# Softmax denominators taken as two pairwise key sums: fixed probability buffers, accumulating DMAs, ones-matmuls and the reuse of the MB bank

A Trainium2 kernel in raw Bass, reviewed for correctness before it was run.

## The reference

~~~python
import numpy as np
import jax
import jax.numpy as jnp
def _softmax(x, axis=-1):
    return jax.nn.softmax(x, axis=axis)
def _gelu(x):
    return jax.nn.gelu(x, approximate=True)
def _silu(x):
    return jax.nn.silu(x)
def _sigmoid(x):
    return jax.nn.sigmoid(x)
def _layernorm(x, axis=-1, eps=1e-05):
    m = jnp.mean(x, axis=axis, keepdims=True)
    v = jnp.var(x, axis=axis, keepdims=True)
    return (x - m) / jnp.sqrt(v + eps)
def _scatter_add(tgt, idx, src, axis=0):
    return tgt.at[idx].add(src)
def _segment_sum(src, seg, n):
    return jax.ops.segment_sum(src, seg, n)
kernel_name = 'mk_cond_resid_d1_seqx_r2_f433bc'
def setup_inputs(seed: int=0):
    np.random.seed(seed)
    _w = jnp.asarray
    def _rec_inputs():
        import jax
        import jax.numpy as jnp
        _rk = jax.random.key(seed)
        x = 7.22e-05 + 1 * jax.random.normal(jax.random.fold_in(_rk, 1), (16, 512, 512), jnp.float32)
        _lenS = 512 - jax.random.randint(jax.random.fold_in(_rk, 7), (16,), 0, max(1, 512 // 4) + 1, jnp.int32)
        _lenS2 = 512 - jax.random.randint(jax.random.fold_in(_rk, 8), (16,), 0, max(1, 512 // 4) + 1, jnp.int32)
        cond_1024 = 0.00782532 + 1.00527 * jax.random.normal(jax.random.fold_in(_rk, 11), (16, 512), jnp.float32)
        return (x, cond_1024)
    x, cond_1024 = _rec_inputs()
    def _L0_cond_setup():
        import jax, jax.numpy as jnp
        import numpy as np
        EPS = 1e-06
        HEADS = 16
        def _layernorm(x, weight=None):
            mu = jnp.mean(x, axis=-1, keepdims=True)
            var = jnp.var(x, axis=-1, keepdims=True)
            y = (x - mu) / jnp.sqrt(var + EPS)
            return y if weight is None else y * weight
        def _apply_rope(x, position):
            e = x.shape[-1]
            t = x.shape[-2]
            x_rope, x_pass = (x[..., :e // 2], x[..., e // 2:])
            xr = x_rope.reshape(*x_rope.shape[:-1], -1, 2)
            pos = position[:t].reshape(1, 1, t, -1, 2)
            cos, sin = (pos[..., 0], pos[..., 1])
            x0, x1 = (xr[..., 0], xr[..., 1])
            rot = jnp.stack([x0 * cos - x1 * sin, x1 * cos + x0 * sin], axis=-1)
            rot = rot.reshape(*rot.shape[:-2], -1)
            return jnp.concatenate([rot.astype(x.dtype), x_pass], axis=-1)
        key = jax.random.key(seed)
        ks = jax.random.split(key, 8)
        B, T, D, TD = (8, 512, 512, 512)
        e = D // HEADS
        s = 0.02
        return {'x': jax.random.normal(ks[0], (B, T, D), jnp.float32), 'time': jax.random.normal(ks[1], (B, 1, TD), jnp.float32), 'position': jax.random.normal(ks[2], (T, e // 4, 2), jnp.float32), 'mod_w': jax.random.normal(ks[3], (TD, 3 * D), jnp.float32) * s, 'mod_b': jax.random.normal(ks[4], (3 * D,), jnp.float32) * s, 'w_qkv': jax.random.normal(ks[5], (D, 3 * D), jnp.float32) * s, 'w_out': jax.random.normal(ks[6], (D, D), jnp.float32) * s, 'q_norm_w': jnp.ones((e,), jnp.float32), 'k_norm_w': jnp.ones((e,), jnp.float32)}
    _L0_cond_all = _L0_cond_setup()
    _L0_cond_in = {k: v for k, v in _L0_cond_all.items() if k in ('position', 'mod_w', 'mod_b', 'w_qkv', 'w_out', 'q_norm_w', 'k_norm_w')}
    del _L0_cond_all
    return {'x': x, 'cond_1024': cond_1024, 'L0_cond_position': _L0_cond_in['position'], 'L0_cond_mod_w': _L0_cond_in['mod_w'], 'L0_cond_mod_b': _L0_cond_in['mod_b'], 'L0_cond_w_qkv': _L0_cond_in['w_qkv'], 'L0_cond_w_out': _L0_cond_in['w_out'], 'L0_cond_q_norm_w': _L0_cond_in['q_norm_w'], 'L0_cond_k_norm_w': _L0_cond_in['k_norm_w']}
def reference(x, cond_1024, L0_cond_position, L0_cond_mod_w, L0_cond_mod_b, L0_cond_w_qkv, L0_cond_w_out, L0_cond_q_norm_w, L0_cond_k_norm_w):
    import jax
    import jax.numpy as jnp
    def _L0_cond_ref(x, time, position, mod_w, mod_b, w_qkv, w_out, q_norm_w, k_norm_w):
        import jax, jax.numpy as jnp
        import numpy as np
        EPS = 1e-06
        HEADS = 16
        def _layernorm(x, weight=None):
            mu = jnp.mean(x, axis=-1, keepdims=True)
            var = jnp.var(x, axis=-1, keepdims=True)
            y = (x - mu) / jnp.sqrt(var + EPS)
            return y if weight is None else y * weight
        def _apply_rope(x, position):
            e = x.shape[-1]
            t = x.shape[-2]
            x_rope, x_pass = (x[..., :e // 2], x[..., e // 2:])
            xr = x_rope.reshape(*x_rope.shape[:-1], -1, 2)
            pos = position[:t].reshape(1, 1, t, -1, 2)
            cos, sin = (pos[..., 0], pos[..., 1])
            x0, x1 = (xr[..., 0], xr[..., 1])
            rot = jnp.stack([x0 * cos - x1 * sin, x1 * cos + x0 * sin], axis=-1)
            rot = rot.reshape(*rot.shape[:-2], -1)
            return jnp.concatenate([rot.astype(x.dtype), x_pass], axis=-1)
        B, T, D = x.shape
        H = HEADS
        e = D // H
        h = _layernorm(x)
        mod = jax.nn.silu(time) @ mod_w + mod_b
        shift, scale, gate = jnp.split(mod, 3, axis=-1)
        h = h * (scale + 1.0) + shift
        qkv = (h @ w_qkv).reshape(B, T, 3, H, e).transpose(2, 0, 3, 1, 4)
        q, k, v = (qkv[0], qkv[1], qkv[2])
        q = _apply_rope(_layernorm(q, q_norm_w), position)
        k = _apply_rope(_layernorm(k, k_norm_w), position)
        scores = jnp.einsum('bhqe,bhke->bhqk', q, k) / jnp.sqrt(jnp.asarray(e, q.dtype))
        attn = jax.nn.softmax(scores, axis=-1)
        o = jnp.einsum('bhqk,bhke->bhqe', attn, v)
        o = o.transpose(0, 2, 1, 3).reshape(B, T, D)
        return o @ w_out * gate
    x = x + _L0_cond_ref(x, cond_1024[:, None, :], L0_cond_position, L0_cond_mod_w, L0_cond_mod_b, L0_cond_w_qkv, L0_cond_w_out, L0_cond_q_norm_w, L0_cond_k_norm_w)
    return x
_drawn_inputs = setup_inputs
def setup_inputs(seed=0):
    import zlib
    import numpy as np
    out = dict(_drawn_inputs(seed))
    spreads = {'L0_cond_q_norm_w': (1.0, 0.6), 'L0_cond_k_norm_w': (1.0, 0.6)}
    factors = {'cond_1024': 2.747,
     'L0_cond_position': 4.199,
     'L0_cond_mod_w': 2.69,
     'L0_cond_mod_b': 8.0,
     'L0_cond_w_qkv': 2.695,
     'L0_cond_w_out': 2.688}
    for name, (base, spread) in spreads.items():
        noise = np.random.default_rng([zlib.crc32(name.encode()), seed]).standard_normal(out[name].shape)
        drawn = base * np.exp(spread * noise) if base else spread * noise
        out[name] = jnp.asarray(drawn.astype(out[name].dtype))
    for name, factor in factors.items():
        out[name] = (out[name] * factor).astype(out[name].dtype)
    return out
~~~

## The kernel before

This version passed the check below.

Parts that the change does not touch are left out, as marked.

~~~python
from contextlib import ExitStack
import concourse.bass as bass
from concourse import mybir
ALU = mybir.AluOpType
ACT = mybir.ActivationFunctionType
AX = mybir.AxisListType
F32 = mybir.dt.float32
F32R = mybir.dt.float32r
P = 128
NEWTON = 4
def cond_attention_kernel(nc, x, cond, position, mod_w, mod_b, w_qkv, w_out, q_norm_w, k_norm_w, out):
    NB, T, D = x.shape
    E = q_norm_w.shape[0]
    H = D // E
    TT = T // P
    DT = D // P
    HG = P // E
    NG = H // HG
    R = E // 2
    PAIRS = R // 2
    EPS = 1e-6
    SCALE = float(E) ** -0.5
    NT = NB * TT
    NS = NB * NG
    assert TT == 4 and DT == 4 and HG == 4 and NG == 4 and NT == NS
    LAST = NS - 1
    mod_rows = nc.dram_tensor("mod_rows", (NB, 3 * D), F32, kind="Internal").ap()
    x_t = x.rearrange("b (t p) d -> b t p d", p=P)
    out_t = out.rearrange("b (t p) d -> b t p d", p=P)
    def tile(n):
        return 0 <= n < NT
    def group(g):
        return 0 <= g < NS
    def sum_buffer(g):
        return 2 * (g % 2)
    def probs_buffer(g, t):
        return 1 if t % 2 else (sum_buffer(g) if t == 0 else 2 - sum_buffer(g))
    def raw_count(n, j):
        return 1 + n + 2 * j if n < 2 else 2 * n + j + 1
    with ExitStack() as ctx:
        def sb(name, shape, dt=F32):
            return ctx.enter_context(nc.sbuf_tensor(name, shape, dt))
        def sem(name):
            return ctx.enter_context(nc.semaphore(name))
        wqkv_hi = sb("wqkv_hi", [P, DT, 3 * D], F32R)
        wqkv_lo = sb("wqkv_lo", [P, DT, 3 * D], F32R)
# ... lines 47 to 82 left out
        SA = ctx.enter_context(nc.psum_tensor("SA", [P, 2, 512], F32))
        SM = ctx.enter_context(nc.psum_tensor("SM", [P, 2, 512], F32))
        MB = ctx.enter_context(nc.psum_tensor("MB", [P, 2, 512], F32))
        O = ctx.enter_context(nc.psum_tensor("O", [P, 512], F32))
        Y = ctx.enter_context(nc.psum_tensor("Y", [P, 512], F32))
        ld_mod = [sem("ld_shift"), sem("ld_scale"), sem("ld_mgate")]
        ld_w = [sem("ld_wq"), sem("ld_wk"), sem("ld_wv")]
        ld_modb = [sem("ld_b_shift"), sem("ld_b_scale"), sem("ld_b_gate")]
        ld_wout, ld_cond, ld_tables = sem("ld_wout"), sem("ld_cond"), sem("ld_tables")
        ld_x = [sem("ld_x0"), sem("ld_x1")]
        ld_first = [sem("ld_f0"), sem("ld_f1"), sem("ld_f2"), sem("ld_f3")]
        ld_res, st_y, ld_gate, ld_ss, ld_last = (
            sem("ld_res"), sem("st_y"), sem("ld_gate"), sem("ld_ss"), sem("ld_last"))
        st_mod, st_gate = sem("st_mod"), sem("st_gate")
        first_added, second_added, third_added = sem("first_added"), sem("second_added"), sem("third_added")
        xT_done, q_done, k_done, v_done, y_done = (
            sem("xT_done"), sem("q_done"), sem("k_done"), sem("v_done"), sem("y_done"))
        qkT_done, qm_done, cT_done, s_done, pv_step, ones_done = (
            sem("qkT_done"), sem("qm_done"), sem("cT_done"), sem("s_done"), sem("pv_step"), sem("ones_done"))
        siluT_done, mod_partial, mod_first, mod_product = (
            sem("siluT_done"), sem("mod_partial"), sem("mod_first"), sem("mod_product"))
        h_hi, squared, raw_out, v_out, o_out, qk_high = (
            sem("h_hi"), sem("squared"), sem("raw_out"), sem("v_out"), sem("o_out"), sem("qk_high"))
        cT_out, s_exp, sum_ln, sum_ready = sem("cT_out"), sem("s_exp"), sem("sum_ln"), sem("sum_ready")
        root_ln, root_guess, first_ln, first_guess = (
            sem("root_ln"), sem("root_guess"), sem("first_ln"), sem("first_guess"))
        w_high = [sem("wq_high"), sem("wk_high"), sem("wv_high")]
        cond_exp, mod_out, gate_out, wout_high = sem("cond_exp"), sem("mod_out"), sem("gate_out"), sem("wout_high")
        x_stats, ss_done, newton_step, x_norm, qk_norm = (
            sem("x_stats"), sem("ss_done"), sem("newton_step"), sem("x_norm"), sem("qk_norm"))
        x_scaled, h_lo, qk_low, max_out, o_scaled, y_gated = (
            sem("x_scaled"), sem("h_lo"), sem("qk_low"), sem("max_out"), sem("o_scaled"), sem("y_gated"))
        o_high, o_low, last_high, last_low, wout_low = (
            sem("o_high"), sem("o_low"), sem("last_high"), sem("last_low"), sem("wout_low"))
        ident_ready, silu_step, silu_ready, siluT_ready, sel_step, parts_out = (
            sem("ident_ready"), sem("silu_step"), sem("silu_ready"), sem("siluT_ready"), sem("sel_step"),
            sem("parts_out"))
        w_step, table_step, tables_ready, stats_set, last_added = (
            sem("w_step"), sem("table_step"), sem("tables_ready"), sem("stats_set"), sem("last_added"))
        w_centred = [sem("wq_centred"), sem("wk_centred")]
        first_stat, first_step = sem("first_stat"), sem("first_step")
        w_low = [sem("wq_low"), sem("wk_low"), sem("wv_low")]
# ... lines 125 to 149 left out
        def x_buffers(n):
            if n < 2:
                return tuple(a[:, 1, n, :].rearrange("p (c t) -> p c t", c=DT) for a in (qk_hi, qk_lo))
            return hT_hi[:, n % 2], hT_lo[:, n % 2]
        def head_rows(i):
            return slice(E * i, E * (i + 1))
        def qm_bank(i):
# ... lines 157 to 161 left out
        def _(sp):
# ... lines 163 to 186 left out
            def load_x(n):
                sp.wait_ge(xT_done, n - 3 if n < TT + 2 else n - 1)
                sp.dma_start(xin[:, n % 2, :], x_t[n // TT, n % TT]).then_inc(ld_x[n % 2], 16)
            def load_gate(b):
# ... lines 191 to 229 left out
            store(NT - 5)
            sp.wait_ge(qkT_done, 2 * NS)
            for t in range(TT):
                sp.dma_start(last_res[t], x_t[NB - 1, t]).then_inc(ld_last, 16)
# ... lines 234 to 239 left out
        def _(pe):
            def transpose_x(n):
# ... lines 242 to 245 left out
                if n - 6 >= 0:
                    pe.wait_ge(s_exp, 2 * (TT * (n - 6) + 1) + 2)
                for k in range(DT):
                    mm = pe.transpose(SA[:, 1, k * P:(k + 1) * P], x_rows(n)[:, k * P:(k + 1) * P], ident[:])
                mm.then_inc(xT_done, 1)
            def project(n, j, bank):
                x_hi, x_lo = x_buffers(n)
                cols = slice(j * D, (j + 1) * D)
# ... lines 254 to 263 left out
                for k in range(DT):
                    mm = pe.matmul(bank, x_hi[:, k, :], wqkv_lo[:, k, cols], start=False, stop=(k == DT - 1))
                mm.then_inc((q_done, k_done, v_done)[j], 1)
            def project_out(n, bank, first, last):
                for m in range(first, last):
                    g, (o, w) = m // 3, ((o_hi, wout_hi), (o_hi, wout_lo), (o_lo, wout_hi))[m % 3]
                    mm = pe.matmul(bank, o[:, g, :], w[:, g, :], start=(m == 0), stop=(m == 11))
                if last == 12:
                    mm.then_inc(y_done, 1)
            def project_last(t, first, last):
                bank = last_banks[t]
# ... lines 275 to 278 left out
                if last == NG:
                    mm.then_inc(y_done, 1)
            def transpose_qk(g, j):
                b, i = g // NG, g % NG
# ... lines 283 to 286 left out
                elif j == 0:
                    pe.wait_ge(max_out, 2 * TT * g)
                for t in range(TT):
                    mm = pe.transpose(MB[:, j, t * P:(t + 1) * P], rows[:, b % 2, t, j, i * P:(i + 1) * P], ident[:])
                mm.then_inc(qkT_done, 1)
            def scores_by_query(g, t):
                n = TT * g + t
                if t == 0:
                    pe.wait_ge(qk_low, 2 * g + 2)
                    if g == 0:
                        pe.wait_ge(mod_out, 4)
                if t == 1 and g >= 2:
                    pe.wait_ge(sum_ln, g - 1)
                if n > 0:
                    pe.wait_ge(max_out, 2 * n)
                if g > 0:
                    pe.wait_ge(s_exp, 2 * (n - TT) + 1)
                cols = slice(t * P, (t + 1) * P)
                for i in range(HG):
                    r = head_rows(i)
                    mm = pe.matmul(qm_bank(i), qk_hi[r, g % 2, 0, cols], qk_hi[r, g % 2, 1, :], start=True, stop=True)
                mm.then_inc(qm_done, 1)
            def transpose_c(g):
                pe.wait_ge(max_out, 2 * TT * (g + 1))
                if g > 0:
                    pe.wait_ge(s_exp, 2 * TT * g)
                for t in range(TT):
                    mm = pe.transpose(SA[:, 0, t * P:(t + 1) * P].bitcast(F32R), cst[:, t, :], ident_r[:])
                mm.then_inc(cT_done, 1)
            def scores_by_key(g, t):
                n = TT * g + t
# ... lines 318 to 322 left out
                if n > 0:
                    pe.wait_ge(s_exp, 2 * n)
                if group(g + 1) or t == 0:
                    pe.wait_ge(max_out, 2 * (n + TT - 1) + 1)
                if t == 2 and tile(g + 6):
                    pe.wait_ge(h_hi, g + 7)
# ... lines 329 to 336 left out
                for i in range(HG):
                    r = head_rows(i)
                    mm = pe.matmul(s_bank(i), ones_r[r, :], cT[r, :], start=False, stop=True)
                mm.then_inc(s_done, 1)
            def weigh_values(g, t):
                n = TT * g + t
                b = g // NG
                pe.wait_ge(s_exp, 2 * n + 2)
                pe.wait_ge(v_out, TT * b + t + 1)
                if t == 0:
                    if g > 0:
                        pe.wait_ge(o_out, g)
                    else:
                        pe.wait_ge(gate_out, 1)
                for i in range(HG):
                    h = HG * (g % NG) + i
                    mm = pe.matmul(O[head_rows(i), :], vals[:, b % 2, t, E * h:E * (h + 1)],
                                   probs[:, probs_buffer(g, t), i, :],
                                   start=(t == 0), stop=(t == TT - 1), skip_group_check=True)
                mm.then_inc(pv_step, 1)
            def add_over_keys(g, bank, buffers):
                for m, a in enumerate(buffers):
                    for i in range(HG):
                        mm = pe.matmul(bank[head_rows(i), :], ones_r[:, 0:E].bitcast(F32), probs[:, a, i, :],
                                       start=(m == 0), stop=(m == len(buffers) - 1), skip_group_check=True)
                mm.then_inc(ones_done, 1)
            pe.wait_ge(consts, 5)
            pe.wait_ge(silu_ready, 1)
            for c in range(DT):
                mm = pe.transpose(SA[:, 0, c * NB:(c + 1) * NB], silu_sb[:, c * P:(c + 1) * P], ident[0:NB, 0:NB])
            mm.then_inc(siluT_done, 1)
            def modulation_parts(j, bank):
                pe.wait_ge(ld_mod[j], 16)
                for c in range(DT):
                    mm = pe.matmul(bank[head_rows(c), :], siluT[:, c, :], modw_raw[j][:, c, :],
                                   start=True, stop=True, skip_group_check=True)
                mm.then_inc(mod_partial, 1)
            pe.wait_ge(siluT_ready, 1)
            modulation_parts(1, SM[:, 1, :])
            modulation_parts(0, SM[:, 0, :])
            pe.wait_ge(sel_step, 4)
            for j in (1, 0):
                pe.wait_ge(parts_out, 2 - j)
                pe.matmul(MB[:, j, :], sel_first, parts_sb[:, j, :], start=True, stop=True).then_inc(mod_first, 1)
            for j in (1, 0):
                pe.matmul(SM[0:NB, j, :], sel, parts_sb[:, j, :], start=True, stop=True).then_inc(mod_product, 1)
            transpose_x(0)
            project(0, 0, Y[:])
# ... lines 385 to 411 left out
            pe.wait_ge(parts_out, 3)
            pe.matmul(O[0:NB, :], sel, parts_sb[:, 2, :], start=True, stop=True).then_inc(mod_product, 1)
            transpose_qk(0, 0)
            transpose_qk(0, 1)
# ... lines 416 to 427 left out
            for s in range(LAST + 1):
# ... lines 429 to 436 left out
                    scores_by_query(s + 1, 0)
                if tile(s + 4):
                    if tile(s + 5):
                        pe.wait_ge(raw_out, raw_count(s + 5, 1))
                    else:
                        pe.wait_ge(y_gated, s - 5)
                    project(s + 4, 2, Y[:])
                scores_by_key(s, 1)
                if s > 0:
                    pe.wait_ge(third_added, 16 * s)
                    if group(s + 1):
                        pe.wait_ge(max_out, 2 * TT * (s + 1) + 2)
                    add_over_keys(s - 1, MB[:, 0, :], (sum_buffer(s - 1),))
                weigh_values(s, 0)
                if group(s + 1):
                    scores_by_query(s + 1, 1)
                n = s - 5
                if n >= 0:
                    if n == 0:
                        pe.wait_ge(wout_low, 1)
                    pe.wait_ge(o_low, n + 1)
                    if tile(s + 4):
# ... lines 459 to 475 left out
                    project(s + 6, 0, Y[:])
                if s == LAST:
                    pe.wait_ge(o_low, s - 3)
                    pe.wait_ge(y_gated, s - 4)
                    project_out(s - 4, Y[:], 0, 12)
                    pe.wait_ge(last_low, 2)
                    pe.wait_ge(max_out, 2 * TT * NS)
                    project_last(0, 0, 2)
                scores_by_key(s, 3)
                weigh_values(s, 2)
                if group(s + 1):
                    scores_by_query(s + 1, 3)
                if tile(s + 6):
                    pe.wait_ge(raw_out, raw_count(s + 6, 0))
                    project(s + 6, 1, Y[:])
                if s == LAST:
                    pe.wait_ge(sum_ln, s)
                    project_last(1, 0, 2)
                    pe.wait_ge(y_gated, s - 3)
                    project_last(2, 0, 2)
            pe.wait_ge(last_low, 3)
            for t in range(3):
                project_last(t, 2, 3)
            weigh_values(LAST, 3)
            pe.wait_ge(second_added, NS)
            add_over_keys(LAST, SM[:, 0, :], (sum_buffer(LAST), probs_buffer(LAST, 3)))
            project_last(3, 0, 3)
            pe.wait_ge(last_low, NG)
            for t in range(TT):
                project_last(t, 3, 4)
        @block.scalar
        def _(act):
            act.preload_act_table_set("natural_log_exp_and_others")
            act.wait_ge(ld_cond, 16)
            act.activation(silu_sb, cond_sb, ACT.Exp, scale=-1.0).then_inc(cond_exp, 1)
            def weight_high(j):
                act.activation(wqkv_hi[:, :, j * D:(j + 1) * D], w_raw[j], ACT.Copy).then_inc(w_high[j], 1)
            def x_high(n):
                act.wait_ge(xT_done, n + 1)
# ... lines 515 to 518 left out
            def guess_first_roots():
                act.wait_ge(stats_set, 2)
                act.wait_ge(first_stat, 2 * TT)
                act.activation(first_rstd[:], first_stats[:, :, 1], ACT.Ln, bias=eps[:]).then_inc(first_ln, 1)
                act.wait_ge(first_ln, 1)
                act.activation(first_rstd[:], first_rstd[:], ACT.Exp, scale=-0.5).then_inc(first_guess, 1)
            def guess_roots(n):
# ... lines 526 to 530 left out
                if n > 2:
                    act.wait_ge(qk_norm, n - 2)
                act.activation(ln_var[:], stats[:, 1:], ACT.Ln, bias=eps[:]).then_inc(root_ln, 1)
                act.wait_ge(root_ln, n - 1)
                act.activation(rstd[:], ln_var[:], ACT.Exp, scale=-0.5).then_inc(root_guess, 1)
            def move_qk(n, j, bank):
                b, t = n // TT, n % TT
                act.wait_ge((q_done, k_done)[j], n + 1)
                if t == 0 and j == 0:
                    if b > 1:
                        act.wait_ge(qkT_done, 2 * NG * (b - 1))
                    elif b == 1:
                        act.wait_ge(mod_partial, 2)
                act.activation(rows[:, b % 2, t, j, :], bank, ACT.Copy).then_inc(raw_out, 1)
            def square(n, j):
                act.wait_ge(raw_out, raw_count(n, j))
                if n > 0 or j > 0:
                    act.wait_ge(ss_done, 2 * n + j)
                act.activation(squares[:], rows[:, (n // TT) % 2, n % TT, j, :], ACT.Square, scale=SCALE
                               ).then_inc(squared, 1)
            def move_v(n, bank):
                b, t = n // TT, n % TT
                act.wait_ge(v_done, n + 1)
# ... lines 554 to 559 left out
                if b > 1:
                    act.wait_ge(pv_step, TT * (NG * (b - 2) + 3) + t + 1)
                act.activation(vals[:, b % 2, t, :], bank, ACT.Copy).then_inc(v_out, 1)
            def move_c(g):
                act.wait_ge(cT_done, g + 1)
                if g > 0:
                    act.wait_ge(s_done, TT * g)
                act.activation(cT[:], SA[:, 0, :], ACT.Copy).then_inc(cT_out, 1)
            def high_qk(g, j):
                act.wait_ge(qkT_done, 2 * g + j + 1)
                if g == 1:
                    act.wait_ge(v_done, 2)
                elif g > 1:
                    act.wait_ge(s_done, TT * (g - 1))
                act.activation(qk_hi[:, g % 2, j, :], MB[:, j, :], ACT.Copy).then_inc(qk_high, 1)
            def move_o(g):
                b = g // NG
                act.wait_ge(pv_step, TT * (g + 1))
                if g == 0:
                    act.wait_ge(st_gate, 16)
                if g == NG:
                    act.wait_ge(wout_low, 1)
                if b > 1:
                    act.wait_ge(o_low, TT * (b - 1))
                act.activation(oT[:, b % 2, g % NG, :], O[:], ACT.Copy).then_inc(o_out, 1)
            def output_high(n):
                b, cols = n // TT, slice((n % TT) * P, (n % TT + 1) * P)
                act.wait_ge(o_scaled, NG * (b + 1))
                if n > 0:
                    act.wait_ge(y_done, n)
                act.activation(o_hi[:], oT[:, b % 2, :, cols], ACT.Copy).then_inc(o_high, 1)
            def log_sums(g, bank):
                act.wait_ge(ones_done, g + 1)
                if g > 0:
                    act.wait_ge(o_scaled, g)
                else:
                    act.wait_ge(parts_out, 3)
                act.activation(sum_inv[:], bank, ACT.Ln).then_inc(sum_ln, 1)
            def inverse_sums(g):
                act.wait_ge(sum_ln, g + 1)
                act.activation(sum_inv[:], sum_inv[:], ACT.Exp, scale=-1.0).then_inc(sum_ready, 1)
            def key_exponentials(g, t, half):
                n = TT * g + t
                if half == 0:
                    act.wait_ge(s_done, n + 1)
                    if t == 0:
                        if g > 0:
                            act.wait_ge(pv_step, n - 1)
                            act.wait_ge(second_added, g)
                        else:
                            act.wait_ge(w_low[0], 1)
                            act.wait_ge(w_low[1], 1)
                    elif t == 1 and g > 0:
                        act.wait_ge(pv_step, n - 1)
                        act.wait_ge(third_added, 16 * g)
                    elif t == 2:
                        if g > 0:
                            act.wait_ge(ones_done, g)
                        else:
                            act.wait_ge(mod_partial, 3)
                    elif t == 3:
                        act.wait_ge(pv_step, n - 1)
                        act.wait_ge(first_added, 16 * (g + 1))
                a = probs_buffer(g, t)
                if half == 0:
                    act.activation(probs[:, a, 2:4, :], SM[:], ACT.Exp).then_inc(s_exp, 1)
                else:
                    act.activation(probs[:, a, 0:2, :], SA[:], ACT.Exp).then_inc(s_exp, 1)
            act.wait_ge(w_centred[0], 1)
            weight_high(0)
            for j in (1, 0):
                act.wait_ge(mod_first, 2 - j)
                act.activation(shift_scale[:, j, :], MB[:, j, :], ACT.Copy, bias=float(j)).then_inc(mod_out, 1)
            guess_first_roots()
            for j in (1, 0):
                act.wait_ge(mod_product, 2 - j)
                act.activation(mod_sb[:, j, :], SM[0:NB, j, :], ACT.Copy, bias=float(j)).then_inc(mod_out, 1)
            x_high(0)
            act.wait_ge(ld_w[2], 16)
# ... lines 639 to 671 left out
            act.wait_ge(mod_product, 3)
            act.activation(mod_sb[:, 2, :], O[0:NB, :], ACT.Copy).then_inc(gate_out, 1)
            high_qk(0, 0)
            high_qk(0, 1)
# ... lines 676 to 681 left out
            for s in range(LAST + 1):
# ... lines 683 to 688 left out
                key_exponentials(s, 0, 0)
                key_exponentials(s, 0, 1)
                if tile(s + 5):
                    square(s + 5, 1)
                if s > 0:
                    move_o(s - 1)
                if tile(s + 4):
                    move_v(s + 4, Y[:])
                key_exponentials(s, 1, 0)
                if s > 0:
                    log_sums(s - 1, MB[:, 0, :])
                key_exponentials(s, 1, 1)
                if s > 0:
                    inverse_sums(s - 1)
                if tile(s + 6):
                    x_high(s + 6)
                if tile(s + 5):
                    guess_roots(s + 7)
                key_exponentials(s, 2, 0)
                key_exponentials(s, 2, 1)
                if s == LAST:
                    output_high(s - 4)
                if s == 1:
                    act.wait_ge(ld_wout, 16)
                    act.activation(wout_hi[:], wout_raw, ACT.Copy).then_inc(wout_high, 1)
                if tile(s + 6):
                    move_qk(s + 6, 0, Y[:])
                key_exponentials(s, 3, 0)
                key_exponentials(s, 3, 1)
                if tile(s + 6):
                    square(s + 6, 0)
                if 0 <= s - 4 and s < LAST:
                    output_high(s - 4)
            log_sums(LAST, SM[:, 0, :])
            inverse_sums(LAST)
        @block.vector
        def _(dve):
            dve.wait_ge(consts, 5)
            dve.tensor_copy(ident_r[:], ident[:]).then_inc(ident_ready, 1)
            dve.memset(eps[:], EPS).then_inc(stats_set, 1)
            dve.memset(stats[:], 1.0).then_inc(stats_set, 1)
            dve.wait_ge(cond_exp, 1)
            dve.tensor_scalar(silu_sb, silu_sb, 1.0, None, ALU.add).then_inc(silu_step, 1)
            dve.wait_ge(silu_step, 1)
            dve.reciprocal(silu_sb, silu_sb).then_inc(silu_step, 1)
# ... lines 734 to 743 left out
            dve.tensor_copy(siluT.rearrange("p c (two b) -> p c two b", two=2),
                            SA[:, 0, 0:DT * NB].rearrange("p (c b) -> p c b", c=DT).unsqueeze(2)
                            .to_broadcast([P, DT, 2, NB])).then_inc(siluT_ready, 1)
            def modulation_sum(m, j, bank):
                dve.wait_ge(ld_modb[j], 16)
                dve.wait_ge(mod_partial, m + 1)
                dve.tensor_tensor(parts_sb[:, j, :], bank, bias_rows[j], ALU.add).then_inc(parts_out, 1)
            def first_statistics(n):
                dve.wait_ge(ld_first[n], 16)
# ... lines 753 to 785 left out
            def inverse_roots(n):
# ... lines 787 to 790 left out
                if n > 2:
                    dve.wait_ge(newton_step, done)
                dve.tensor_scalar(half_var[:], stats[:, 1:], EPS, -0.5, ALU.add, ALU.mult).then_inc(newton_step, 1)
                dve.wait_ge(root_guess, n - 1)
                dve.tensor_tensor(newton[:], rstd[:], rstd[:], ALU.mult).then_inc(newton_step, 1)
# ... lines 796 to 833 left out
            def maxima(g, t):
                n = TT * g + t
                dve.wait_ge(qm_done, n + 1)
                if t == 0 and g > 0:
                    dve.wait_ge(cT_done, g)
                heads = cst[:, t, :].rearrange("p (h e) -> p h e", e=E)
                for half, bank in enumerate((SM, MB)):
                    dve.tensor_reduce(heads[:, 2 * half:2 * half + 2, 0], bank[:], AX.X, ALU.max, negate=True
                                      ).then_inc(max_out, 1)
            def add_third_keys(g):
                to = probs[:, sum_buffer(g)].rearrange("p h n -> p (h n)")
                dve.wait_ge(s_exp, 2 * (TT * g + 2) + 2)
                dve.wait_ge(first_added, 16 * (g + 1))
                dve.tensor_tensor(to, to, probs[:, probs_buffer(g, 2)].rearrange("p h n -> p (h n)"), ALU.add
                                  ).then_inc(second_added, 1)
            def apply_gate(n, bank, to):
                dve.wait_ge(y_done, n + 1)
                if n % TT == 0:
                    dve.wait_ge(ld_gate, 16 * (n // TT + 1))
                if 0 < n < NT - TT:
                    dve.wait_ge(res_added, n)
                dve.tensor_tensor(to, bank, gate[:], ALU.mult).then_inc(y_gated, 1)
            def last_parts(g):
                dve.wait_ge(o_scaled, NS - NG + g + 1)
                if g == 0:
                    dve.wait_ge(v_done, NT)
                if g == 2:
                    dve.wait_ge(s_done, TT * (NS - 1))
                dve.tensor_copy(last_hi[g], oT[:, 1, g, :]).then_inc(last_high, 1)
                dve.wait_ge(last_high, g + 1)
                dve.tensor_tensor(last_lo[g], oT[:, 1, g, :], last_hi[g].bitcast(F32), ALU.subtract
                                  ).then_inc(last_low, 1)
            def weight_mean(j):
                dve.wait_ge(ld_w[j], 16)
                w = w_raw[j].rearrange("p c (h e) -> p c h e", e=E)
                dve.tensor_reduce(w_mean[:, j], w, AX.X, ALU.add).then_inc(w_step, 1)
                dve.wait_ge(w_step, 2 * j + 1)
                dve.tensor_scalar(w_mean[:, j], w_mean[:, j], 1.0 / E, None, ALU.mult).then_inc(w_step, 1)
# ... lines 872 to 955 left out
            for s in range(LAST + 1):
# ... lines 957 to 960 left out
                    aggregate_x(s + 7)
                if s > 0 and tile(s + 5):
                    square_sums(s + 5, 0)
                if group(s + 1):
                    low_qk(s + 1, 0)
                    low_qk(s + 1, 1)
                    maxima(s + 1, 0)
                if tile(s + 5):
                    square_sums(s + 5, 1)
                if group(s + 1):
                    maxima(s + 1, 1)
                if tile(s + 6):
                    x_low(s + 6)
                if s - 5 >= 0:
                    apply_gate(s - 5, Y[:], gated[:])
                if tile(s + 5):
                    inverse_roots(s + 7)
                    normalize_qk(s + 5)
                if group(s + 1):
                    maxima(s + 1, 2)
                add_third_keys(s)
                if s == 1:
                    dve.wait_ge(wout_high, 1)
                    dve.tensor_tensor(wout_lo[:], wout_raw, wout_hi[:].bitcast(F32), ALU.subtract
                                      ).then_inc(wout_low, 1)
                if group(s + 1):
                    maxima(s + 1, 3)
                if s == LAST:
                    last_parts(0)
                    last_parts(1)
                    last_parts(2)
                    apply_gate(s - 4, Y[:], gated[:])
            dve.wait_ge(sum_ready, NS)
            dve.wait_ge(pv_step, TT * NS)
            dve.tensor_tensor(oT[:, 1, NG - 1, :], O[:], sum_inv[:], ALU.mult).then_inc(o_scaled, 1)
            last_parts(NG - 1)
            dve.wait_ge(ld_last, 16 * TT)
            for t in range(TT):
                n = NT - TT + t
                apply_gate(n, last_banks[t], last_gated[t])
                dve.wait_ge(y_gated, n + 1)
                dve.tensor_tensor(last_res[t], last_res[t], last_gated[t], ALU.add).then_inc(last_added, 1)
        @block.gpsimd
        def _(pool):
            pool.memset(ident[:], 0.0).then_inc(consts, 1)
            for rows_of_bias in bias_rows:
                pool.memset(rows_of_bias, 0.0).then_inc(bias_set, 1)
            pool.memset(ones_r[:].bitcast(F32), 1.0).then_inc(consts, 1)
            pool.memset(cst[:].bitcast(F32), 0.0).then_inc(consts, 1)
            pool.wait_ge(consts, 3)
            pool.affine_select(out=ident[:], in_=ident[:], compare_op=ALU.not_equal, fill=1.0, base=0,
                               pattern=[[-1, P]], channel_multiplier=1).then_inc(consts, 2)
            def weight_low(j):
                pool.wait_ge(w_high[j], 1)
                cols = slice(j * D, (j + 1) * D)
                pool.tensor_tensor(wqkv_lo[:, :, cols], w_raw[j], wqkv_hi[:, :, cols].bitcast(F32), ALU.subtract
                                   ).then_inc(w_low[j], 1)
            def rotate(n, j):
                pool.wait_ge(qk_norm, n + 1)
                b, t = n // TT, n % TT
                m = 6 * n + 3 * j
# ... lines 1022 to 1024 left out
                if m > 0:
                    pool.wait_ge(rope_step, m)
                pool.tensor_tensor(pair_part[:].rearrange("p h (i two) -> p h i two", two=2), swapped,
                                   rope_pair[:, t, j, :].rearrange("p (i two) -> p i two", two=2)
                                   .unsqueeze(1).to_broadcast([P, H, PAIRS, 2]), ALU.mult
                                   ).then_inc(rope_step, 1)
                pool.wait_ge(rope_step, m + 1)
                pool.tensor_tensor(r, r, rope_same[:, t, j, :].unsqueeze(1).to_broadcast([P, H, E]),
                                   ALU.mult).then_inc(rope_step, 1)
                pool.wait_ge(rope_step, m + 2)
                pool.tensor_tensor(r[:, :, 0:R], r[:, :, 0:R], pair_part[:], ALU.add).then_inc(rope_step, 1)
            def add_residual(n):
                pool.wait_ge(y_gated, n + 1)
                pool.wait_ge(ld_res, 16 * (n + 1))
                pool.tensor_tensor(xres[:], xres[:], gated[:], ALU.add).then_inc(res_added, 1)
            def add_keys(g, t):
                pool.wait_ge(s_exp, 2 * (TT * g + t) + 2)
                if t == 1:
                    pool.wait_ge(pv_step, TT * g + 1)
                else:
                    pool.wait_ge(second_added, g + 1)
                pool.dma_start(probs[:, sum_buffer(g)].rearrange("p h n -> p (h n)"),
                               probs[:, probs_buffer(g, t)].rearrange("p h n -> p (h n)"), accum_op=ALU.add
                               ).then_inc(first_added if t == 1 else third_added, 16)
            def scale_o(g):
                o = oT[:, (g // NG) % 2, g % NG, :]
                pool.wait_ge(sum_ready, g + 1)
                pool.wait_ge(o_out, g + 1)
                pool.tensor_tensor(o, o, sum_inv[:], ALU.mult).then_inc(o_scaled, 1)
            def output_low(n):
                b, cols = n // TT, slice((n % TT) * P, (n % TT + 1) * P)
                pool.wait_ge(o_high, n + 1)
                pool.tensor_tensor(o_lo[:], oT[:, b % 2, :, cols], o_hi[:].bitcast(F32), ALU.subtract
                                   ).then_inc(o_low, 1)
            weight_low(0)
            weight_low(2)
            pool.wait_ge(tables_ready, 1)
            for n in range(5):
                rotate(n, 0)
# ... lines 1064 to 1068 left out
                if s - 5 >= 0:
                    add_residual(s - 5)
                if tile(s + 5):
                    rotate(s + 5, 0)
                    rotate(s + 5, 1)
                if s < LAST:
                    add_keys(s, 3)
                if s - 4 >= 0:
                    output_low(s - 4)
            add_residual(LAST - 4)
_INS = ["x", "cond_1024", "L0_cond_position", "L0_cond_mod_w", "L0_cond_mod_b", "L0_cond_w_qkv",
        "L0_cond_w_out", "L0_cond_q_norm_w", "L0_cond_k_norm_w"]
def kernel(**inputs):
    import numpy as _np
    import concourse.bacc as _bacc
    from concourse import mybir as _mybir
    from concourse.bass_utils import run_bass_kernel_spmd as _run
    nc = _bacc.Bacc("TRN2", target_bir_lowering=False, num_devices=1)
    arrays, args = {}, []
    for name in _INS:
        a = _np.ascontiguousarray(inputs[name])
        arrays[f"in_{name}_dram"] = a
        args.append(nc.dram_tensor(f"in_{name}_dram", a.shape, _mybir.dt.from_np(a.dtype),
                                   kind="ExternalInput").ap())
    shape = tuple(inputs["x"].shape)
    args.append(nc.dram_tensor("out_0_dram", shape, _mybir.dt.float32, kind="ExternalOutput").ap())
# ... lines 1095 to 1098 left out
~~~

## The change

The vector engine's addition of the third key tile into the running sum is removed. Each group now makes two pair sums by accumulating DMA, tile 1 into tile 0 and tile 3 into tile 2. The tensor engine reduces each pair over keys with a ones-matmul; the scalar engine copies the first result into `sum_inv` and the vector engine adds the second before the logarithm. The probability buffers no longer alternate between groups, so buffer 0 is free before the group ends.

~~~diff
--- before.py
+++ after.py
@@ -30,12 +30,10 @@
     def tile(n):
         return 0 <= n < NT
     def group(g):
         return 0 <= g < NS
-    def sum_buffer(g):
-        return 2 * (g % 2)
-    def probs_buffer(g, t):
-        return 1 if t % 2 else (sum_buffer(g) if t == 0 else 2 - sum_buffer(g))
+    def probs_buffer(t):
+        return 1 if t % 2 else t
     def raw_count(n, j):
         return 1 + n + 2 * j if n < 2 else 2 * n + j + 1
     with ExitStack() as ctx:
         def sb(name, shape, dt=F32):
@@ -93,9 +91,9 @@
         ld_first = [sem("ld_f0"), sem("ld_f1"), sem("ld_f2"), sem("ld_f3")]
         ld_res, st_y, ld_gate, ld_ss, ld_last = (
             sem("ld_res"), sem("st_y"), sem("ld_gate"), sem("ld_ss"), sem("ld_last"))
         st_mod, st_gate = sem("st_mod"), sem("st_gate")
-        first_added, second_added, third_added = sem("first_added"), sem("second_added"), sem("third_added")
+        first_added, second_added = sem("first_added"), sem("second_added")
         xT_done, q_done, k_done, v_done, y_done = (
             sem("xT_done"), sem("q_done"), sem("k_done"), sem("v_done"), sem("y_done"))
         qkT_done, qm_done, cT_done, s_done, pv_step, ones_done = (
             sem("qkT_done"), sem("qm_done"), sem("cT_done"), sem("s_done"), sem("pv_step"), sem("ones_done"))
@@ -103,16 +101,18 @@
             sem("siluT_done"), sem("mod_partial"), sem("mod_first"), sem("mod_product"))
         h_hi, squared, raw_out, v_out, o_out, qk_high = (
             sem("h_hi"), sem("squared"), sem("raw_out"), sem("v_out"), sem("o_out"), sem("qk_high"))
         cT_out, s_exp, sum_ln, sum_ready = sem("cT_out"), sem("s_exp"), sem("sum_ln"), sem("sum_ready")
+        first_summed = sem("first_summed")
         root_ln, root_guess, first_ln, first_guess = (
             sem("root_ln"), sem("root_guess"), sem("first_ln"), sem("first_guess"))
         w_high = [sem("wq_high"), sem("wk_high"), sem("wv_high")]
         cond_exp, mod_out, gate_out, wout_high = sem("cond_exp"), sem("mod_out"), sem("gate_out"), sem("wout_high")
         x_stats, ss_done, newton_step, x_norm, qk_norm = (
             sem("x_stats"), sem("ss_done"), sem("newton_step"), sem("x_norm"), sem("qk_norm"))
         x_scaled, h_lo, qk_low, max_out, o_scaled, y_gated = (
             sem("x_scaled"), sem("h_lo"), sem("qk_low"), sem("max_out"), sem("o_scaled"), sem("y_gated"))
+        sum_added = sem("sum_added")
         o_high, o_low, last_high, last_low, wout_low = (
             sem("o_high"), sem("o_low"), sem("last_high"), sem("last_low"), sem("wout_low"))
         ident_ready, silu_step, silu_ready, siluT_ready, sel_step, parts_out = (
             sem("ident_ready"), sem("silu_step"), sem("silu_ready"), sem("siluT_ready"), sem("sel_step"),
@@ -295,9 +295,11 @@
                     pe.wait_ge(qk_low, 2 * g + 2)
                     if g == 0:
                         pe.wait_ge(mod_out, 4)
                 if t == 1 and g >= 2:
-                    pe.wait_ge(sum_ln, g - 1)
+                    pe.wait_ge(sum_added, g - 1)
+                if t == 3 and g >= 1:
+                    pe.wait_ge(first_summed, g)
                 if n > 0:
                     pe.wait_ge(max_out, 2 * n)
                 if g > 0:
                     pe.wait_ge(s_exp, 2 * (n - TT) + 1)
@@ -350,16 +352,16 @@
                         pe.wait_ge(gate_out, 1)
                 for i in range(HG):
                     h = HG * (g % NG) + i
                     mm = pe.matmul(O[head_rows(i), :], vals[:, b % 2, t, E * h:E * (h + 1)],
-                                   probs[:, probs_buffer(g, t), i, :],
+                                   probs[:, probs_buffer(t), i, :],
                                    start=(t == 0), stop=(t == TT - 1), skip_group_check=True)
                 mm.then_inc(pv_step, 1)
-            def add_over_keys(g, bank, buffers):
-                for m, a in enumerate(buffers):
-                    for i in range(HG):
-                        mm = pe.matmul(bank[head_rows(i), :], ones_r[:, 0:E].bitcast(F32), probs[:, a, i, :],
-                                       start=(m == 0), stop=(m == len(buffers) - 1), skip_group_check=True)
+            def add_over_keys(g, t, bank):
+                pe.wait_ge(first_added if t == 0 else second_added, 16 * (g + 1))
+                for i in range(HG):
+                    mm = pe.matmul(bank[head_rows(i), :], ones_r[:, 0:E].bitcast(F32), probs[:, t, i, :],
+                                   start=True, stop=True, skip_group_check=True)
                 mm.then_inc(ones_done, 1)
             pe.wait_ge(consts, 5)
             pe.wait_ge(silu_ready, 1)
             for c in range(DT):
@@ -442,12 +444,11 @@
                         pe.wait_ge(y_gated, s - 5)
                     project(s + 4, 2, Y[:])
                 scores_by_key(s, 1)
                 if s > 0:
-                    pe.wait_ge(third_added, 16 * s)
                     if group(s + 1):
                         pe.wait_ge(max_out, 2 * TT * (s + 1) + 2)
-                    add_over_keys(s - 1, MB[:, 0, :], (sum_buffer(s - 1),))
+                    add_over_keys(s - 1, 2, MB[:, 0, :])
                 weigh_values(s, 0)
                 if group(s + 1):
                     scores_by_query(s + 1, 1)
                 n = s - 5
@@ -481,25 +482,27 @@
                     pe.wait_ge(last_low, 2)
                     pe.wait_ge(max_out, 2 * TT * NS)
                     project_last(0, 0, 2)
                 scores_by_key(s, 3)
+                if group(s + 1):
+                    pe.wait_ge(max_out, 2 * TT * (s + 1) + 6)
+                add_over_keys(s, 0, MB[:, 0, :])
                 weigh_values(s, 2)
                 if group(s + 1):
                     scores_by_query(s + 1, 3)
                 if tile(s + 6):
                     pe.wait_ge(raw_out, raw_count(s + 6, 0))
                     project(s + 6, 1, Y[:])
                 if s == LAST:
-                    pe.wait_ge(sum_ln, s)
+                    pe.wait_ge(first_summed, NS)
                     project_last(1, 0, 2)
                     pe.wait_ge(y_gated, s - 3)
                     project_last(2, 0, 2)
             pe.wait_ge(last_low, 3)
             for t in range(3):
                 project_last(t, 2, 3)
             weigh_values(LAST, 3)
-            pe.wait_ge(second_added, NS)
-            add_over_keys(LAST, SM[:, 0, :], (sum_buffer(LAST), probs_buffer(LAST, 3)))
+            add_over_keys(LAST, 2, SM[:, 0, :])
             project_last(3, 0, 3)
             pe.wait_ge(last_low, NG)
             for t in range(TT):
                 project_last(t, 3, 4)
@@ -587,15 +590,18 @@
                 act.wait_ge(o_scaled, NG * (b + 1))
                 if n > 0:
                     act.wait_ge(y_done, n)
                 act.activation(o_hi[:], oT[:, b % 2, :, cols], ACT.Copy).then_inc(o_high, 1)
-            def log_sums(g, bank):
-                act.wait_ge(ones_done, g + 1)
+            def move_first_sum(g):
+                act.wait_ge(ones_done, 2 * g + 1)
                 if g > 0:
                     act.wait_ge(o_scaled, g)
                 else:
                     act.wait_ge(parts_out, 3)
-                act.activation(sum_inv[:], bank, ACT.Ln).then_inc(sum_ln, 1)
+                act.activation(sum_inv[:], MB[:, 0, :], ACT.Copy).then_inc(first_summed, 1)
+            def log_sums(g):
+                act.wait_ge(sum_added, g + 1)
+                act.activation(sum_inv[:], sum_inv[:], ACT.Ln).then_inc(sum_ln, 1)
             def inverse_sums(g):
                 act.wait_ge(sum_ln, g + 1)
                 act.activation(sum_inv[:], sum_inv[:], ACT.Exp, scale=-1.0).then_inc(sum_ready, 1)
             def key_exponentials(g, t, half):
@@ -603,25 +609,24 @@
                 if half == 0:
                     act.wait_ge(s_done, n + 1)
                     if t == 0:
                         if g > 0:
-                            act.wait_ge(pv_step, n - 1)
-                            act.wait_ge(second_added, g)
+                            act.wait_ge(ones_done, 2 * g - 1)
                         else:
                             act.wait_ge(w_low[0], 1)
                             act.wait_ge(w_low[1], 1)
                     elif t == 1 and g > 0:
                         act.wait_ge(pv_step, n - 1)
-                        act.wait_ge(third_added, 16 * g)
+                        act.wait_ge(second_added, 16 * g)
                     elif t == 2:
                         if g > 0:
-                            act.wait_ge(ones_done, g)
+                            act.wait_ge(ones_done, 2 * g)
                         else:
                             act.wait_ge(mod_partial, 3)
                     elif t == 3:
                         act.wait_ge(pv_step, n - 1)
                         act.wait_ge(first_added, 16 * (g + 1))
-                a = probs_buffer(g, t)
+                a = probs_buffer(t)
                 if half == 0:
                     act.activation(probs[:, a, 2:4, :], SM[:], ACT.Exp).then_inc(s_exp, 1)
                 else:
                     act.activation(probs[:, a, 0:2, :], SA[:], ACT.Exp).then_inc(s_exp, 1)
@@ -694,12 +699,11 @@
                     move_o(s - 1)
                 if tile(s + 4):
                     move_v(s + 4, Y[:])
                 key_exponentials(s, 1, 0)
-                if s > 0:
-                    log_sums(s - 1, MB[:, 0, :])
                 key_exponentials(s, 1, 1)
                 if s > 0:
+                    log_sums(s - 1)
                     inverse_sums(s - 1)
                 if tile(s + 6):
                     x_high(s + 6)
                 if tile(s + 5):
@@ -713,14 +717,15 @@
                     act.activation(wout_hi[:], wout_raw, ACT.Copy).then_inc(wout_high, 1)
                 if tile(s + 6):
                     move_qk(s + 6, 0, Y[:])
                 key_exponentials(s, 3, 0)
+                move_first_sum(s)
                 key_exponentials(s, 3, 1)
                 if tile(s + 6):
                     square(s + 6, 0)
                 if 0 <= s - 4 and s < LAST:
                     output_high(s - 4)
-            log_sums(LAST, SM[:, 0, :])
+            log_sums(LAST)
             inverse_sums(LAST)
         @block.vector
         def _(dve):
             dve.wait_ge(consts, 5)
@@ -839,14 +844,12 @@
                 heads = cst[:, t, :].rearrange("p (h e) -> p h e", e=E)
                 for half, bank in enumerate((SM, MB)):
                     dve.tensor_reduce(heads[:, 2 * half:2 * half + 2, 0], bank[:], AX.X, ALU.max, negate=True
                                       ).then_inc(max_out, 1)
-            def add_third_keys(g):
-                to = probs[:, sum_buffer(g)].rearrange("p h n -> p (h n)")
-                dve.wait_ge(s_exp, 2 * (TT * g + 2) + 2)
-                dve.wait_ge(first_added, 16 * (g + 1))
-                dve.tensor_tensor(to, to, probs[:, probs_buffer(g, 2)].rearrange("p h n -> p (h n)"), ALU.add
-                                  ).then_inc(second_added, 1)
+            def add_sums(g, bank):
+                dve.wait_ge(ones_done, 2 * g + 2)
+                dve.wait_ge(first_summed, g + 1)
+                dve.tensor_tensor(sum_inv[:], sum_inv[:], bank, ALU.add).then_inc(sum_added, 1)
             def apply_gate(n, bank, to):
                 dve.wait_ge(y_done, n + 1)
                 if n % TT == 0:
                     dve.wait_ge(ld_gate, 16 * (n // TT + 1))
@@ -966,8 +969,10 @@
                     low_qk(s + 1, 1)
                     maxima(s + 1, 0)
                 if tile(s + 5):
                     square_sums(s + 5, 1)
+                if s > 0:
+                    add_sums(s - 1, MB[:, 0, :])
                 if group(s + 1):
                     maxima(s + 1, 1)
                 if tile(s + 6):
                     x_low(s + 6)
@@ -977,9 +982,8 @@
                     inverse_roots(s + 7)
                     normalize_qk(s + 5)
                 if group(s + 1):
                     maxima(s + 1, 2)
-                add_third_keys(s)
                 if s == 1:
                     dve.wait_ge(wout_high, 1)
                     dve.tensor_tensor(wout_lo[:], wout_raw, wout_hi[:].bitcast(F32), ALU.subtract
                                       ).then_inc(wout_low, 1)
@@ -989,8 +993,9 @@
                     last_parts(0)
                     last_parts(1)
                     last_parts(2)
                     apply_gate(s - 4, Y[:], gated[:])
+            add_sums(LAST, SM[:, 0, :])
             dve.wait_ge(sum_ready, NS)
             dve.wait_ge(pv_step, TT * NS)
             dve.tensor_tensor(oT[:, 1, NG - 1, :], O[:], sum_inv[:], ALU.mult).then_inc(o_scaled, 1)
             last_parts(NG - 1)
@@ -1038,15 +1043,12 @@
                 pool.wait_ge(ld_res, 16 * (n + 1))
                 pool.tensor_tensor(xres[:], xres[:], gated[:], ALU.add).then_inc(res_added, 1)
             def add_keys(g, t):
                 pool.wait_ge(s_exp, 2 * (TT * g + t) + 2)
-                if t == 1:
-                    pool.wait_ge(pv_step, TT * g + 1)
-                else:
-                    pool.wait_ge(second_added, g + 1)
-                pool.dma_start(probs[:, sum_buffer(g)].rearrange("p h n -> p (h n)"),
-                               probs[:, probs_buffer(g, t)].rearrange("p h n -> p (h n)"), accum_op=ALU.add
-                               ).then_inc(first_added if t == 1 else third_added, 16)
+                pool.wait_ge(pv_step, TT * g + t)
+                pool.dma_start(probs[:, probs_buffer(t - 1)].rearrange("p h n -> p (h n)"),
+                               probs[:, probs_buffer(t)].rearrange("p h n -> p (h n)"), accum_op=ALU.add
+                               ).then_inc(first_added if t == 1 else second_added, 16)
             def scale_o(g):
                 o = oT[:, (g // NG) % 2, g % NG, :]
                 pool.wait_ge(sum_ready, g + 1)
                 pool.wait_ge(o_out, g + 1)
@@ -1074,8 +1076,9 @@
                 if s < LAST:
                     add_keys(s, 3)
                 if s - 4 >= 0:
                     output_low(s - 4)
+            add_keys(LAST, 3)
             add_residual(LAST - 4)
 _INS = ["x", "cond_1024", "L0_cond_position", "L0_cond_mod_w", "L0_cond_mod_b", "L0_cond_w_qkv",
         "L0_cond_w_out", "L0_cond_q_norm_w", "L0_cond_k_norm_w"]
 def kernel(**inputs):
~~~

## The check

The check is the build for the chip, then a run in the instruction-level simulator with its race detector on. The run must end, and the outputs must be finite and agree with the reference within bounds. The ways it can end:

A. it passes
B. a data race: two accesses to the same memory (SBUF, PSUM or DRAM) that nothing orders, a PSUM bank conflict among them
C. a semaphore race: a wait that different increments can meet, or an increment or clear that is not ordered with a wait and can change what the wait sees
D. deadlock or hang: instructions wait on each other for ever, whether the build finds the cycle, the simulator stops, or the run times out
E. NaN or inf turns up in an output or on the way
F. wrong values: finite, but they differ from the reference by more than the check allows
G. a read of memory that was never written or still holds another tile's data, or an access out of bounds
H. the build refuses the kernel: no space, an operand or instruction that the hardware rules do not allow, or a check of the builder such as low-precision accumulation
I. the chip stops the program with an error

## The review, before the run

**Probability buffers.**
- Buffer 0 is written by `key_exponentials(g, 0)`, read by `weigh_values(g, 0)`, accumulated into by `add_keys(g, 1)` and read by `add_over_keys(g, 0)`.
- The DMA waits for `pv_step` 4g+1 and for `s_exp` through tile 1. The ones-matmul waits for `first_added` 16(g+1).
- The next write waits for `ones_done` 2g-1. The PE order is (0,0), (0,2), (1,0), (1,2) and so on, so pair (g-1, 0) is increment 2(g-1)+1 = 2g-1. This is correct.
- The `pv_step` wait dropped at t=0 protected the old alternating buffer. The read of buffer 0 is already covered by the t=3 wait of group g-1.
- Buffer 2: the DMA waits for `pv_step` 4g+3, so `weigh_values(g, 2)` has finished. The rewrite waits for `ones_done` 2g, which is pair (g-1, 2).
- Buffer 1: tile 3 waits for `first_added`. Tile 1 of the next group waits for `second_added` 16g and `pv_step` 4g.

**DMA semaphores.** Consecutive DMAs on `first_added` or on `second_added` cannot overlap. The exponentials that enable the later one waited for the full count of the earlier one, so partial counts cannot mix.

**Bank `MB[:, 0]`.**
- The first sum enters after `max_out` 8(s+1)+6, when `maxima(s+1, 2)` has read both halves. It is read by `move_first_sum(s)`. `scores_by_query(s+1, 3)` waits for `first_summed` s+1 before it overwrites the bank.
- The second sum enters after `max_out` 8(s+1)+2 and is read by `add_sums(s-1)`. `scores_by_query(s+1, 1)` waits for `sum_added` s.
- Group 1 at t=1 has no wait and needs none, because no second sum exists yet.

**Last trip, the place that deserves the least trust.** No `scores_by_query` runs there, so no `sum_added` wait separates `add_over_keys(LAST-1, 2, MB)` from `add_over_keys(LAST, 0, MB)`. With LAST = 63, PE waits for `y_gated` 59 before `scores_by_key(63, 3)`. That increment comes from `apply_gate(58)`, which follows `add_sums(62)` in the vector engine's queue in the same trip. `last_low` 2 comes later still on that engine. VectorE is a strict FIFO, so the read is over. The order is indirect but present, provided the detector carries in-order completion across semaphores. It already must do so for PE, where only the last matmul of a batch signals.

Afterwards `project_last(1, ...)` waits for `first_summed` NS, which replaces the old `sum_ln` wait for what is evidently the same bank. The final second sum uses `SM[:, 0]`, whose last exponential finished before `weigh_values(LAST, 3)`.

**`sum_inv`.** The order is copy, add, log, exp, scale, with waits on `first_summed`, `sum_added`, `sum_ln`, `sum_ready` and `o_scaled`. `move_first_sum(g)` waits for `o_scaled` g, so `scale_o(g-1)` has read the old value. Group 0 keeps the `parts_out` 3 wait.

**Deadlock.**
- In trip s, `log_sums(s-1)` needs `add_sums(s-1)`. That needs the PE sum after `scores_by_key(s, 1)`, `maxima(s+1, 0)` and the DMA issued in trip s-1. None of these needs the later `x_high(s+6)`.
- `move_first_sum(s)` needs `add_keys(s, 1)`, `maxima(s+1, 2)` and `scale_o(s-1)`, none of which waits for `key_exponentials(s, 3, 1)`.
- `scores_by_key(s, 3)` already waited for the first half of `maxima(s+1, 2)`, so the new wait asks for only one more reduction.
- `add_keys(LAST, 3)` sits after `output_low(LAST-4)`. PE needs that output before it issues `scores_by_key(LAST, 3)`, so the placement avoids a cycle. The delayed `add_residual(LAST-4)` feeds only a store.

**Removed vector wait.** `add_third_keys` also made DVE observe `s_exp`. The visible PE users wait for `s_exp` themselves, and `wout_lo` waits for `wout_high`, which comes later on ACT.

**Numerics and legality.** The fp32 terms are the same in another order. `tensor_tensor` takes one PSUM input. Each quadrant's ones-matmul uses `start=True, stop=True`, so no partial group is open in that bank. One semaphore is added net. Nothing new reads unwritten memory.

The remaining risk is an elided line that depends on the old counts of `ones_done` or `second_added`, or a detector that rejects the indirect order in the last trip.

A 0.84, B 0.08, C 0.01, D 0.04, E 0.005, F 0.015, G 0.005, H 0.004, I 0.001

Forecast: A.

## The result

The version passed the check. It also gave the right result on a Trainium2 chip.

## An earlier try

An earlier version of this change deadlocked:

~~~text
DeadlockException: Deadlock detected!
simulate(): machine quiescent with 5 timeline(s) still parked — deadlock:
  core 0 I-14592: parked on SemWait { wait: SyncWait { sync_type: semaphore, id: 177, ant_name: Some("o_low"), wait_mode: sem_ge_imm, wait_value: Some(60), wait_reg: None }, receive_overhead_ns: 12 }
  core 0 I-18721: parked on SemWait { wait: SyncWait { sync_type: semaphore, id: 135, ant_name: Some("s_done"), wait_mode: sem_ge_imm, wait_value: Some(256), wait_reg: None }, receive_overhead_ns: 4 }
  core 0 I-22273: parked on SemWait { wait: SyncWait { sync_type: semaphore, id: 131, ant_name: Some("y_done"), wait_mode: sem_ge_imm, wait_value: Some(60), wait_reg: None }, receive_overhead_ns: 11 }
  core 0 I-24081: parked on SemWait { wait: SyncWait { sync_type: semaphore, id: 149, ant_name: Some("s_exp"), wait_mode: sem_ge_imm, wait_value: Some(512), wait_reg: None }, receive_overhead_ns: 8 }
  core 0 I-495: parked on SemWait { wait: SyncWait { sync_type: semaphore, id: 202, ant_name: Some("res_added"), wait_mode: sem_ge_imm, wait_value: Some(60), wait_reg: None }, receive_overhead_ns: 0 }
  Core 0: PE waits for PL, PL waits for ACT, ACT waits for PE.
[cut]
~~~

From that version to this one:

~~~diff
--- before.py
+++ after.py
@@ -1067,21 +1067,23 @@
             for s in range(LAST + 1):
                 add_keys(s, 1)
                 if s > 0:
                     scale_o(s - 1)
                 if s - 5 >= 0:
                     add_residual(s - 5)
                 if tile(s + 5):
                     rotate(s + 5, 0)
                     rotate(s + 5, 1)
-                add_keys(s, 3)
+                if s < LAST:
+                    add_keys(s, 3)
                 if s - 4 >= 0:
                     output_low(s - 4)
+            add_keys(LAST, 3)
             add_residual(LAST - 4)
 _INS = ["x", "cond_1024", "L0_cond_position", "L0_cond_mod_w", "L0_cond_mod_b", "L0_cond_w_qkv",
         "L0_cond_w_out", "L0_cond_q_norm_w", "L0_cond_k_norm_w"]
 def kernel(**inputs):
     import numpy as _np
     import concourse.bacc as _bacc
     from concourse import mybir as _mybir
     from concourse.bass_utils import run_bass_kernel_spmd as _run
     nc = _bacc.Bacc("TRN2", target_bir_lowering=False, num_devices=1)
~~~

## Why

**The order on Pool in the last trip, which the earlier try decides.**
- On Pool, the earlier version placed `add_keys(63, 3)` before `output_low(59)`. On PE, `pe.wait_ge(o_low, s - 3)`, which is 60, stands before `scores_by_key(s, 3)`. On ACT, `key_exponentials(63, 3, 0)` stands before the second half.
- `add_keys(63, 3)` waits for `s_exp` 2·255+2 = 512, the second half's increment. The first half waits for `s_done` 256, which `scores_by_key(63, 3)` gives. PE has not reached it, because `o_low` 60 comes from `output_low(59)`, still queued behind `add_keys(63, 3)`.
- The parked waits carry these three numbers, and the tool names the cycle PE, PL, ACT.
- In earlier trips the printed PE code asks only for `o_low` n+1 = s-4, which Pool gave one trip before. `add_keys(s, 3)` may therefore stand ahead of `output_low(s - 4)` there.
- The fix restores `if s < LAST:` and issues `add_keys(LAST, 3)` after the loop. Its own waits, `s_exp` 512 and `pv_step` 255, need nothing that Pool does later.

**Counts of `ones_done`.** PE issues (0,0), (0,2), (1,0) and so on, so pair (g,0) is 2g+1, pair (g,2) is 2g+2, and the total is 128. `key_exponentials` rewrites buffer 0 after 2g-1 and buffer 2 after 2g, the last reads by group g-1. The old wait `ones_done, g` would name an earlier increment than the one meant, although `log_sums(g - 1)`, which stands before that rewrite on ACT, already waits for `sum_added` g, and DVE gives that only after `ones_done` 2g.

**Accumulating DMAs.** The Trainium skill's page "DMA: Bandwidth & Descriptors" says that such a DMA reads its destination and writes it later, with nothing held in between.
- `pool.wait_ge(pv_step, TT * g + t)` lets PE finish reading the destination first. The ones-matmul waits for 16(g+1).
- The next DMA on either semaphore needs an exponential that waited for the previous DMA's full count, so counts cannot mix.

**Bank `MB[:, 0]`.**
- The second sum of s-1 enters after `maxima(s+1, 0)`. `add_sums` reads it, and `scores_by_query(s+1, 1)` waits for `sum_added` s.
- The first sum of s enters after `maxima(s+1, 2)`. `move_first_sum` reads it, and `scores_by_query(s+1, 3)` waits for `first_summed` s+1.
- While a next group exists, `add_sums(s - 1)` on DVE must lie between `maxima(s+1, 0)` and `maxima(s+1, 1)`. Placed before `maxima(s+1, 0)`, it would wait for `ones_done` 2s while PE waits for that very maximum. Placed after `maxima(s+1, 1)`, it would stand behind a `qm_done` that PE withholds until `sum_added` s. Both would deadlock (not run).
- In the last trip there are no query scores. PE's wait for `y_gated` 59 comes from `apply_gate(58)`, which stands after `add_sums(62)` on DVE, so the bank has been read.

**`sum_inv`.** Copy, add, log and exponential are chained by `first_summed`, `sum_added` and `sum_ln`. `move_first_sum(g)` waits for `o_scaled` g, so the scaling of group g-1 has read the old value. The same fp32 terms are summed in another order.

**Not settled.** No run has one of the other waits removed, so none is shown to be necessary. Among the lines left out are `last_banks` and the `store` body. That `first_summed` NS guards the bank of `project_last(1, ...)` is inferred from the wait it replaces.

## On a chip

The simulator's pass leaves open how the accumulating DMAs and the engines fall in time on silicon; the DMA page of the Trainium skill says nothing holds the destination bytes during an accumulate. The code's waits, on the full DMA counts and on `pv_step` and `ones_done`, are what protect them, and this version also gave the right result on a Trainium2 chip, though no count of repeated runs is given.

## The review in hindsight

The review forecast A and was right. The deciding step was the deadlock paragraph: it saw that `add_keys(LAST, 3)` "sits after `output_low(LAST-4)`" and that PE needs that output before `scores_by_key(LAST, 3)`. The earlier try failed on exactly the opposite order. The last-trip argument through `y_gated` 59 was also worked out with the right numbers, and the run with the race detector reported nothing there.

One statement is too narrow: "The delayed `add_residual(LAST-4)` feeds only a store." In the printed SP code, `store(NT - 5)` stands before the DMAs into `last_res`, and DVE waits for `ld_last` 16·TT before the final gating. In the failed run one timeline was parked on `res_added` 60, the count that `add_residual(59)` gives. The body of `store` is left out, but this suggests that the residual also gates the last loads. It does no harm, because `add_keys(LAST, 3)` needs only `s_exp` 512 and `pv_step` 255, and neither waits for those loads.

## What to carry to other kernels

When an instruction with a new wait is put into an in-order queue, list what stands behind it in that queue and ask whether another engine needs any of it before it can satisfy the wait. Do this separately for the first and last trips: here one position of `add_keys(s, 3)` worked in earlier trips and deadlocked in the last, where PE asks for `o_low` one step sooner. When a semaphore gains a second increment per trip, renumber every wait on it from the order in which its producer issues.
